# A change to a kernel

A Trainium2 kernel in raw Bass. Each change is traced through the code before it is run; then its result is given, and at the end why.

## The inputs

From the reference program:

~~~python
kernel_name = 'mk_conv_seq_d4_conv_nhwc768_r2_fec910'
~~~

The reference program's inputs, by name, type and shape:

~~~text
x: float32 [2, 64, 64, 384]
L0_conv_w1: float32 [2, 8, 48, 48]
L0_conv_b1: float32 [2, 8, 48]
L0_conv_w2: float32 [2, 8, 48, 48]
L0_conv_b2: float32 [2, 8, 48]
L1_conv_w1: float32 [2, 8, 48, 48]
L1_conv_b1: float32 [2, 8, 48]
L1_conv_w2: float32 [2, 8, 48, 48]
L1_conv_b2: float32 [2, 8, 48]
L2_conv_w1: float32 [8, 48, 48, 2]
L2_conv_b1: float32 [8, 48, 2]
L2_conv_w2: float32 [8, 48, 48, 2]
L2_conv_b2: float32 [8, 48, 2]
L3_conv_w1: float32 [2, 8, 48, 48]
L3_conv_b1: float32 [2, 8, 48]
L3_conv_w2: float32 [2, 8, 48, 48]
L3_conv_b2: float32 [2, 8, 48]
~~~

## The kernel

This version passes the check below. Parts that the changes do not touch are left out, as marked.

~~~python
import numpy as np
B, H, W, C = 2, 64, 64, 384
NB = 8
BS = C // NB
P = 128
NT = C // P
HP = H // 2
KW = W // 2 + 1
Q = 64
TOK = H * W
MODES = KW * H
BANK = 512
# ... lines 13 to 19 left out
PASS_GROUPS = len(GROUPS)
# ... lines 21 to 25 left out
STEPS = 2 * PASS_STEPS
ALL_STEPS = B * STEPS
ALL_GROUPS = PASSES * PASS_GROUPS
STEP_COLS = 2 * H * max(GROUPS)
ITEMS = 2 * PASS_GROUPS
# ... lines 31 to 37 left out
Y_SLOTS = 3
# ... lines 39 to 45 left out
A_ROUNDS, C_ROUNDS = ALL_STEPS + 6, ALL_STEPS + L3_LAG + 3
# ... lines 47 to 69 left out
def order():
    o = [("S1", 0, v) for v in range(S1_UNITS)]
    for r in range(A_ROUNDS):
        if r < ALL_STEPS:
            o += [("S2", r)]
        if 0 <= r - 4 < ALL_STEPS:
# ... lines 76 to 82 left out
        if 0 <= r - 1 < ALL_STEPS:
# ... lines 84 to 86 left out
        if 0 <= r - 2 < ALL_STEPS:
# ... lines 88 to 96 left out
        if 0 <= r - ALL_STEPS - 4 < 2:
            o += [("CF", 0, r - ALL_STEPS - 4)]
# ... lines 99 to 102 left out
    for z in range(1, ITEMS + 2):
        if z < ITEMS:
            o += [("H1", z, 0), ("H1", z, 1)]
        if z < ITEMS:
            if 2 <= z + 1 < ITEMS:
# ... lines 108 to 111 left out
        if z < ITEMS:
            o += [("H1", z, 2), ("H1", z, 3)]
            if 2 <= z + 1 < ITEMS:
# ... lines 115 to 117 left out
        if z < ITEMS:
            o += [("H2", z, 1)]
    for r in range(C_ROUNDS):
        if r < ALL_STEPS:
# ... lines 122 to 124 left out
        if 0 <= r - L3_LAG < ALL_STEPS:
            o += [("3L3", r - L3_LAG)]
        if r < ALL_STEPS:
# ... lines 128 to 131 left out
        if 0 <= r - L3_LAG < ALL_STEPS:
            o += [("4L3", r - L3_LAG)]
        if 0 <= r - L3_LAG - 1 < ALL_STEPS:
# ... lines 135 to 144 left out
        self.vec, self.act, v, a = {}, {}, 0, 0
# ... lines 146 to 219 left out
def build(nc, x, consts, fwd_c_dram, inv_c_dram, conv_w3, conv_w4, conv_bias, l1_w3, l1_bias, l1_q, l1_e, l1_t,
# ... lines 221 to 229 left out
    with ctx:
        def sb(name, n):
            return ctx.enter_context(nc.sbuf_tensor(name, [P, n], F32))
        def sem(name):
            return ctx.enter_context(nc.semaphore(name))
# ... lines 235 to 314 left out
        def y(m, side):
            n = 2 * 2 * H * GROUPS[m // 2]
            at = m % Y_SLOTS * 4 * STEP_COLS + side * n
            return RX[0:FOLD_ROWS + 1, at:at + n].rearrange("p (t k a h) -> p t k a h", t=2, a=2, h=H)
        def plane(m, side, a):
            return y(m, side)[:, :, :, a]
        def in_region(region, at, sizes):
            views = []
            for n in sizes:
                views.append(region[:, at:at + n])
                at += n
            return views
        fwd_c = RF[0:FOLD_ROWS + 1, :]
        uv0, uv1, v3, v4, inv_c = in_region(RG, 0, [4 * N, 4 * N, V3, V4, INV])
        assert 8 * N + V3 + V4 + INV <= G_COLS
        an1, s_sum0, s_sum1 = in_region(RG, G_COLS, [PAIRS * N] * 3)
        assert 3 * PAIRS * N <= G_COLS
        an0, kf0, c0, c1 = in_region(RX, b_at, [PAIRS * N, PAIRS * N, N, N])
        assert Y_SLOTS * 4 * STEP_COLS <= BM_AT and b_at + 2 * PAIRS * N + 2 * N <= BM_AT + BM_SLOTS * BM_COLS
        kf1, r0, r1 = in_region(RD, 0, [PAIRS * N] * 3)
        assert 3 * PAIRS * N <= (D_SLOTS + TURN_SLOTS) * TURN_COLS
        raw0, s0, s1 = in_region(RA, 0, [PAIRS * N] * 3)
        assert 3 * PAIRS * N <= A_SLOTS * STEP_COLS
        rc0, rc1 = in_region(RN, W3 + W4 + NB, [N, N])
        assert W3 + W4 + NB + 2 * N <= AN_SLOTS * MODES
        fwd_c_view = fwd_c.rearrange("p (t f m r) -> p t f m r", t=2, f=2, r=P)
        inv_c_view = inv_c.rearrange("p (m f c) -> p m f c", m=2, f=2)
        v3_view = v3.rearrange("p (s g r) -> p s g r", s=2, r=ROWS)
        v4_view = v4.rearrange("p (b r) -> p b r", r=HALF)
        def by_pair(a):
            return a.rearrange("p (g n) -> p g n", n=N)
        uv = [a.rearrange("p (f t n) -> p f t n", f=2, t=2) for a in (uv0, uv1)]
        cos_part = [c0, c1]
        cos_sum = [rc0, rc1]
        kf = [by_pair(a) for a in (kf0, kf1)]
        result = [a.rearrange("p (t s n) -> p t s n", t=2, s=2) for a in (r0, r1)]
        an = [by_pair(a) for a in (an0, an1)]
        raw = by_pair(raw0)
        s_of = [a.rearrange("p (f g n) -> p f g n", f=2, g=2) for a in (s0, s1)]
        s_sum = [a.rearrange("p (f g n) -> p f g n", f=2, g=2) for a in (s_sum0, s_sum1)]
        prep, prep_at, at = {}, {}, 0
        for name, n in (("va0", NB // 2 * BS), ("va1", NB // 2 * BS), ("vn0", NB // 2 * BS), ("vn1", NB // 2 * BS),
                        ("vas", NB // 2 * BS), ("vad", NB // 2 * BS), ("vns", NB // 2 * BS), ("vnd", NB // 2 * BS),
                        ("v", V3), ("q0", NB * ROWS), ("q1", NB * ROWS), ("q", NB * ROWS),
                        ("e0", NB * BS), ("e1", NB * BS), ("d", NB * BS), ("e", NB * BS),
                        ("t0", NB * BS), ("t1", NB * BS), ("w4", V4)):
            prep[name] = RG[:, at:at + n]
            prep_at[name] = at
            at += n
        assert at <= 2 * G_COLS
        psum = ctx.enter_context(nc.psum_tensor("psum", [P, UNITS * UNIT], F32))
        def unit(key):
            at = plan.unit[key] % UNITS * UNIT
            return psum[:, at:at + UNIT]
        def banks(key):
            return unit(key).rearrange("p (a n) -> p a n", a=2)
        filled = sem("filled")
        vec_emptied = sem("vec_emptied")
        act_emptied = sem("act_emptied")
        dft_w_loaded = sem("dft_w_loaded")
        consts_loaded = sem("consts_loaded")
        lambda_set = sem("lambda_set")
        pads_zeroed = sem("pads_zeroed")
        x_loaded = [sem(f"x_loaded{k}") for k in range(X_PARTS)]
        stage_stored = [sem(f"stage_stored{s}") for s in range(STAGE_SLOTS)]
        first_stage_stored = [sem(f"first_stage_stored{k}") for k in range(X_PARTS)]
        bm_loaded = [sem(f"bm_loaded{s}") for s in range(BM_SLOTS)]
        turned_stored = [sem(f"turned_stored{s}") for s in range(TURN_SLOTS)]
        g_loaded = [sem(f"g_loaded{s}") for s in range(2)]
        prep_loaded = sem("prep_loaded")
        prep_zeroed = sem("prep_zeroed")
        prep_step = sem("prep_step")
        prep_stored = sem("prep_stored")
        conv_loaded = [sem(f"conv_loaded{n}") for n in range(3)]
        conv_signed = sem("conv_signed")
        fwd_loaded = sem("fwd_loaded")
        mix_loaded = sem("mix_loaded")
        folded = sem("folded")
        updated = sem("updated")
        modes_stored = [sem(f"modes_stored{s}") for s in range(A_SLOTS)]
        flipped_stored = [sem(f"flipped_stored{s}") for s in range(AN_SLOTS)]
# ... lines 396 to 401 stand in the diff
        s_folded = sem("s_folded")
        s_joined = sem("s_joined")
        result_stored = [sem(f"result_stored{b}") for b in range(B)]
        modes_loaded = [sem(f"modes_loaded{s}") for s in range(C_SLOTS)]
        update_loaded = [sem(f"update_loaded{s}") for s in range(R_SLOTS)]
        out_stored = [sem(f"out_stored{s}") for s in range(OUT_SLOTS)]
        def wait_filled(eng, key):
            eng.wait_ge(filled, plan.unit[key] + 1)
        def wait_emptied(eng, key):
            if key in plan.vec:
                eng.wait_ge(vec_emptied, plan.vec[key])
            if key in plan.act:
                eng.wait_ge(act_emptied, plan.act[key])
        def wait_modes_stored(eng, s):
            eng.wait_ge(modes_stored[s % A_SLOTS], 32 * (s // A_SLOTS + 1))
        def wait_last_modes_stored(eng):
            for s in range(ALL_STEPS - A_SLOTS, ALL_STEPS):
                wait_modes_stored(eng, s)
        def wait_stage_stored(eng, p, k):
            m = p * X_PARTS + k
            halves = sum(n % STAGE_SLOTS == m % STAGE_SLOTS for n in range(min(m + 1, X_PARTS)))
            eng.wait_ge(stage_stored[m % STAGE_SLOTS], 64 * (m // STAGE_SLOTS + 1) - 32 * halves)
            if p == 0:
                eng.wait_ge(first_stage_stored[k], 32)
        def wait_bm_loaded(eng, e):
            eng.wait_ge(bm_loaded[e % BM_SLOTS], 16 * (e // BM_SLOTS + 1))
        def wait_turned_stored(eng, e):
            eng.wait_ge(turned_stored[e % TURN_SLOTS], 64 * (e // TURN_SLOTS + 1))
        def g_uses(p):
            return sum(16 * (8 if m == 2 * PASSES - 1 else 1) for m in range(p % 2, p + 1, 2))
        def wait_flipped_stored(eng, p, g):
            m = p * PASS_PAIRS + g
            eng.wait_ge(flipped_stored[m % AN_SLOTS], 16 * (m // AN_SLOTS + 1))
        def spectrum_rows(b):
            c0 = b * BS + (b >= NB // 2)
            return slice(c0, c0 + BS)
        def updates_a(s):
            return s + 1
        def c_updates():
            counts, k = {}, ALL_STEPS
            for r in range(ALL_STEPS + L3_LAG):
                if r == 0:
                    for s in (0, 1):
                        k += 1
                        counts["J", s] = k
                if r + 2 < ALL_STEPS:
                    k += 1
                    counts["J", r + 2] = k
                if r < ALL_STEPS:
                    k += 1
                    counts["L2", r] = k
                if r >= L3_LAG:
                    k += 1
                    counts["L3", r - L3_LAG] = k
            return counts
        c_count = c_updates()
        def wait_updated_c(eng, *key):
            eng.wait_ge(updated, c_count[key])
        def edges_of(s):
            return 2 if step_of(s)[0] == 0 else 0
        def stage_views(p, k, x):
            at = (4 * k + x) * X_HP
            return (rows_along_w[p, at:at + X_HP].rearrange("y q r -> q y r"),
                    stage(p, k)[x * HP:(x + 1) * HP].rearrange("q (y r) -> q y r", r=PASS_ROWS))
        block = ctx.enter_context(nc.Block())
        @block.sync
        def _(sp):
            first, n_first = const_at["dft_w"]
            assert first == 0
            sp.dma_start(const[:, 0:n_first], consts[:, 0:n_first]).then_inc(dft_w_loaded, 16)
            def load_x(p, k):
                sp.dma_start(X(k), x[p, k]).then_inc(x_loaded[k], 16)
            def store_stage(p, k, parts):
                wait_emptied(sp, ("S1", p, 2 * k))
                wait_emptied(sp, ("S1", p, 2 * k + 1))
                for x in range(parts):
                    dst, src = stage_views(p, k, x)
                    sp.dma_start(dst, src).then_inc(stage_stored[(p * X_PARTS + k) % STAGE_SLOTS], 16)
            def load_bm(e):
                p, q, _, _ = group_of(e)
# ... lines 482 to 491 left out
            def wait_g_free(p):
# ... lines 493 to 496 left out
                elif p in (4, 5):
                    wait_filled(sp, ("CI", ITEMS - 1, 1))
# ... lines 499 to 528 left out
            def load_y(m):
                q, i = m // 2, m % 2
                if m >= Y_SLOTS:
                    sp.wait_ge(y_joined, 2 * B * ((m - Y_SLOTS) // 2 + 1))
# ... lines 533 to 535 left out
                loaded = y_loaded[m % Y_SLOTS]
# ... lines 537 to 542 left out
                at = m % Y_SLOTS * 4 * STEP_COLS
# ... lines 544 to 577 left out
                    k = r - first_transform_round(p)
                    if 0 <= k < X_PARTS:
                        store_stage(p, k, 4)
                        if p + 1 < PASSES:
                            load_x(p + 1, k)
                e = (r + 4) // 2
                if r % 2 == 0 and BM_SLOTS <= e < ALL_GROUPS:
                    wait_filled(sp, ("S2", 2 * (e - BM_SLOTS) + 1))
                    load_bm(e)
                for p in range(PASSES - 1):
                    if r == 10 * p + 16:
                        load_g(p)
                if r == 36:
                    sp.wait_ge(zero_stored, 16 * B)
                    for m in range(B):
                        load_y(m)
                if r == 38:
                    load_y(B)
                if r == 41:
                    wait_filled(sp, ("6A", 2, PASS_PAIRS - 1, FLIP_UNITS - 1))
                    sp.dma_start(v3, first_mix).then_inc(mix_loaded, 16)
                    sp.dma_start(v4[0:ROWS], second_mix).then_inc(mix_loaded, 16)
                    sp.dma_start(inv_c, inv_c_dram).then_inc(mix_loaded, 16)
                    for g in range(PASS_PAIRS):
                        wait_flipped_stored(sp, 1, g)
                    load_an(0)
            load_g(PASSES - 1)
            load_y(3)
            wait_filled(sp, ("S4", ALL_STEPS - 1))
            load_conv(1)
            wait_filled(sp, ("6A", PASSES - 1, PASS_PAIRS - 1, FLIP_UNITS - 1))
            for g in range(PASS_PAIRS):
                wait_flipped_stored(sp, PASSES - 1, g)
            load_an(1)
            load_conv(2)
            for z in range(ITEMS - 2):
                wait_filled(sp, ("H1", z, PAIRS - 1))
                load_an(z + 2)
                if z + 4 < ITEMS:
                    load_y(z + 4)
            def load_step(s):
                q, g, k0, nk = step_of(s)
                i = s // STEPS
                if s >= C_SLOTS:
                    wait_filled(sp, ("TC", s - C_SLOTS))
                dst = modes_c(s).rearrange("p (k a h) -> p k a h", a=2, h=H)
                for b in range(2):
                    sp.dma_start(dst[b * HALF:b * HALF + BS], spectrum[i, spectrum_rows(2 * g + b), k0:k0 + nk]
                                 ).then_inc(modes_loaded[s % C_SLOTS], 16)
                if s >= R_SLOTS:
                    wait_updated_c(sp, "J", s - R_SLOTS)
                sp.wait_ge(result_stored[i], 48 * (q + 1))
                dst = update_c(s).rearrange("p (a n) -> p a n", a=2)
                n0, cols = k0 * H, nk * H
                for b in range(2):
                    upper = g // 2
                    c0 = (2 * g + b) * BS - upper * (FOLD - 1)
                    rows = slice(b * HALF, b * HALF + BS)
                    for a in range(2):
                        sp.dma_start(dst[rows, a], update[i, a ^ upper, c0:c0 + BS, n0:n0 + cols]
                                     ).then_inc(update_loaded[s % R_SLOTS], 16)
            sp.wait_ge(y_joined, 2 * ITEMS)
            for r in range(-5, C_ROUNDS):
                if r + 5 < ALL_STEPS:
                    load_step(r + 5)
                e = (r - L3_LAG - 4) // 2
                if r % 2 == 0 and 0 <= e < ALL_GROUPS:
                    for part in range(2):
                        wait_emptied(sp, ("5C", e, part))
                    store_turned(ALL_GROUPS + e)
                for p in range(PASSES):
                    if p < PASSES - 1 and r == 10 * p + 15:
                        load_g(PASSES + p)
                    elif p == PASSES - 1 and r == 10 * p + 11:
                        load_g_part(PASSES + p, 0)
            load_g_part(2 * PASSES - 1, 1)
        @block.gpsimd
        def _(pool):
            def store_an(p, g):
                wait_emptied(pool, ("6A", p, g, FLIP_UNITS - 1))
# ... lines 658 to 663 stand in the diff
                nc.gpsimd.memset(pad, 0.0).then_inc(pads_zeroed, 1)
            zeros = RN[0:KW, 0:2 * H]
            nc.gpsimd.memset(zeros, 0.0).then_inc(zero_set, 1)
            pool.wait_ge(zero_set, 1)
            for i in range(B):
                pool.dma_start(spectrum[i, FOLD].rearrange("k a h -> k (a h)"), zeros).then_inc(zero_stored, 16)
            for k in range(X_PARTS):
                wait_emptied(pool, ("S1", 0, 2 * k))
                wait_emptied(pool, ("S1", 0, 2 * k + 1))
                for x in range(2, 4):
                    dst, src = stage_views(0, k, x)
                    pool.dma_start(dst, src).then_inc(first_stage_stored[k], 16)
            nc.gpsimd.memset(prep["w4"][0:ROWS], 0.0).then_inc(prep_zeroed, 1)
            nc.gpsimd.memset(prep["v"], 0.0).then_inc(prep_zeroed, 1)
            for r in range(A_ROUNDS):
                s = r - 3
                if 0 <= s < ALL_STEPS:
                    i, (q, g, k0, nk) = s // STEPS, step_of(s)
                    stored = modes_stored[s % A_SLOTS]
                    src = modes_a(s).rearrange("p (k a h) -> p k a h", a=2, h=H)
                    pool.wait_ge(updated, updates_a(s))
                    for b in range(2):
                        pool.dma_start(spectrum[i, spectrum_rows(2 * g + b), k0:k0 + nk], src[b * HALF:b * HALF + BS]
                                       ).then_inc(stored, 16)
                if r == PREP_ROUND + 1:
                    pool.wait_ge(prep_step, PREP_STEPS)
                    pool.dma_start(first_mix, prep["v"]).then_inc(prep_stored, 16)
                    pool.dma_start(second_mix, prep["w4"][0:ROWS]).then_inc(prep_stored, 16)
                for p in range(PASSES - 1):
# ... lines 693 to 701 stand in the diff
                    wait_emptied(pool, ("CI", z, t))
                for sign in range(2):
                    dst = update[b, sign, 0:FOLD, n0:n0 + n].rearrange("(t p) n -> p t n", t=2)
                    pool.dma_start(dst, result[b][0:FOLD_ROWS, :, sign, 0:n]).then_inc(result_stored[b], 16)
                last = update[b, :, FOLD:FOLD + 1, n0:n0 + n].rearrange("s c n -> c s n")
                pool.dma_start(last, result[b][FOLD_ROWS:FOLD_ROWS + 1, 1, :, 0:n]).then_inc(result_stored[b], 16)
            for p in range(PASSES):
                for k in range(X_PARTS):
                    wait_emptied(pool, ("6C", p, 2 * k))
                    wait_emptied(pool, ("6C", p, 2 * k + 1))
                    pool.dma_start(out[p, k], out_slot(p, k)).then_inc(out_stored[(p * X_PARTS + k) % OUT_SLOTS], 16)
            for s in range(OUT_SLOTS):
                pool.wait_ge(out_stored[s], 16 * (PASSES * X_PARTS // OUT_SLOTS))
        @block.tensor
        def _(pe):
            def take(key):
                at = plan.unit[key]
                if at >= UNITS:
                    wait_emptied(pe, plan.order[at - UNITS])
                return unit(key)
            def s1(p, v):
                key, k = ("S1", p, v), v // 2
                if v % 2 == 0:
                    pe.wait_ge(x_loaded[k], 16 * (p + 1))
                bank = take(key)
                n = 2 * PASS_C
                for to in range(2):
                    at = (to * X_HP // 2 + v % 2 * 2) * PASS_C
                    for j in range(2):
                        rows = slice(j * HALF, (j + 1) * HALF)
                        mm = nc.tensor.matmul(bank[to * HALF:(to + 1) * HALF, j * BANK:j * BANK + n], dft_w[rows],
                                              X(k)[rows, at:at + n], start=True, stop=True)
                mm.then_inc(filled, 1)
            def prep_product():
                bank = take(("PR",))
                pe.wait_ge(prep_step, PREP_OPERANDS)
                for b in range(NB):
                    mm = nc.tensor.matmul(bank[0:ROWS, b * BS:(b + 1) * BS], prep["q"][0:BS, b * ROWS:(b + 1) * ROWS],
                                          prep["e"][0:BS, b * BS:(b + 1) * BS], start=True, stop=True)
                mm.then_inc(filled, 1)
            def s2(s):
                key, e = ("S2", s), s // PASS_PAIRS
                _, g, k0, nk = step_of(s)
                bank = take(key)
                if s == 0:
                    pe.wait_ge(consts_loaded, 16)
                if s % PASS_PAIRS == 0:
                    wait_bm_loaded(pe, e)
                cols = slice(g % PASS_PAIRS * ROWS, (g % PASS_PAIRS + 1) * ROWS)
                for k in range(nk):
                    at, of = (max(k - 1, 0), k + 1 if k < 2 else 0) if k0 == 0 else (k, 0)
                    mm = nc.tensor.matmul(bank[0:ROWS, k * P:(k + 1) * P], Bm(e)[:, at, cols], dft_h[:, of * P:(of + 1) * P],
                                          start=True, stop=True)
                mm.then_inc(filled, 1)
            def mix_first(key, layer, n, src):
                _, g, _, nk = step_of(n)
                bank = take(key)
                src = src.rearrange("p (k a h) -> p k a h", a=2, h=H)
                for a in range(2):
                    for b in range(2):
                        rows = slice(b * HALF, b * HALF + BS)
                        dst = bank[0:ROWS, b * BANK:b * BANK + nk * H].rearrange("p (k h) -> p k h", h=H)
                        mm = nc.tensor.matmul(dst, w3[layer][rows, a, g], src[rows, :, a], start=a == 0, stop=a == 1)
                mm.then_inc(filled, 1)
            def mix_second(key, layer, n, slot, first):
                _, g, _, nk = step_of(n)
                bank = take(key)
                wait_emptied(pe, first)
                for a in range(2):
                    for b in range(2):
                        mm = nc.tensor.matmul(bank[b * HALF:(b + 1) * HALF, a * BANK:a * BANK + nk * H],
                                              w4[layer][0:ROWS, g, b, a],
                                              hidden(slot)[0:ROWS, b * N:b * N + nk * H],
                                              start=True, stop=True)
                mm.then_inc(filled, 1)
            def turn(key, n, src):
                nk = step_of(n)[3]
                bank = take(key)
                for k in range(nk):
                    mm = nc.tensor.transpose(bank[:, k * P:k * P + ROWS], src[0:ROWS, k * P:(k + 1) * P],
# ... lines 782 to 1109 left out
        def _(vec):
# ... lines 1111 to 1114 left out
            def fold(re, im):
# ... lines 1116 to 1120 left out
                nc.vector.tensor_tensor(zr[:, :, 1:H], re[:, :, 1:H], re[:, :, H - 1:0:-1], ALU.add)
# ... lines 1122 to 1125 left out
            def add_to(modes, s, src, edges, edge_scale):
# ... lines 1127 to 1130 left out
                k = slice(edges, nk)
                if edges:
                    fold(src[:, 0, 0:edges], src[:, 1, 0:edges])
                last = nc.vector.tensor_tensor(m[:, :, k], m[:, :, k], src[:, :, k], ALU.add)
                if edges:
                    vec.wait_ge(folded, folds_done)
                    for a in range(2):
                        z = folds[0:ROWS, a * edges * H:(a + 1) * edges * H].rearrange("p (k h) -> p k h", h=H)
                        last = nc.vector.scalar_tensor_tensor(out=m[:, a, 0:edges], in0=z, scalar=edge_scale,
                                                              in1=m[:, a, 0:edges], op0=ALU.mult, op1=ALU.add)
                updates += 1
                if edges:
                    fold_added = updates
                last.then_inc(updated, 1)
            def shrink(key, n, slot):
                dst, src = o_views(key, n, slot)
                vec.wait_ge(act_emptied, plan.act[key])
                nc.vector.scalar_tensor_tensor(out=dst, in0=src, scalar=LAMBDA / 64 if key[0] == "S4" else LAMBDA, in1=dst, op0=ALU.add, op1=ALU.min
                                               ).then_inc(vec_emptied, 1)
            def join(s):
                vec.wait_ge(modes_loaded[s % C_SLOTS], 32 * (s // C_SLOTS + 1))
                vec.wait_ge(update_loaded[s % R_SLOTS], 64 * (s // R_SLOTS + 1))
                add_to(modes_c(s), s, update_c(s), edges_of(s), 1.0)
            def step(ins):
                nonlocal steps
                steps += 1
                ins.then_inc(prep_step, 1)
            def after_steps():
                vec.wait_ge(prep_step, steps)
            def blocks(name, r, n=P):
                return prep[name][0:n].rearrange("p (b r) -> p b r", r=r)
            def prepare_q():
                vec.wait_ge(prep_loaded, 64)
                q0, q1, q = (blocks(n, ROWS, BS) for n in ("q0", "q1", "q"))
                step(nc.vector.tensor_tensor(q[:, :, 0:HALF], q0[:, :, 0:HALF], q1[:, :, 0:HALF], ALU.add))
                step(nc.vector.tensor_tensor(q[:, :, HALF:], q0[:, :, HALF:], q1[:, :, HALF:], ALU.subtract))
            def prepare_e():
                step(nc.vector.tensor_tensor(prep["e"][0:BS], prep["e0"][0:BS], prep["e1"][0:BS], ALU.subtract))
                for x0, x1, total, diff in (("va0", "va1", "vas", "vad"), ("vn0", "vn1", "vns", "vnd")):
                    step(nc.vector.tensor_tensor(prep[total], prep[x0], prep[x1], ALU.add))
                    step(nc.vector.tensor_tensor(prep[diff], prep[x0], prep[x1], ALU.subtract))
            def halve_q():
                after_steps()
                q = blocks("q", ROWS, BS)
                step(nc.vector.tensor_scalar(q[:, :, 0:BS], q[:, :, 0:BS], 0.5, None, ALU.mult))
                step(nc.vector.tensor_scalar(q[:, :, HALF:], q[:, :, HALF:], 0.5, None, ALU.mult))
            def finish_e():
                step(nc.vector.scalar_tensor_tensor(out=prep["e"][0:BS], in0=prep["e"][0:BS], scalar=0.5,
                                                    in1=prep["d"][0:BS], op0=ALU.mult, op1=ALU.add))
                assert steps == PREP_OPERANDS
                step(nc.vector.tensor_tensor(prep["t0"][0:ROWS], prep["t0"][0:ROWS], prep["t1"][0:ROWS], ALU.add))
            def halve_v():
                vec.wait_ge(prep_zeroed, 2)
                v = prep["v"].rearrange("p (s g r) -> p s g r", s=2, r=ROWS)
                vas, vad, vns, vnd = (blocks(n, BS) for n in ("vas", "vad", "vns", "vnd"))
                for s, lo, part in ((0, 0, vas), (0, HALF, vad), (1, 0, vnd), (1, HALF, vns)):
                    step(nc.vector.tensor_scalar(v[:, s, :, lo:lo + BS], part, 0.5, None, ALU.mult))
            def halve_t():
                after_steps()
                step(nc.vector.tensor_scalar(prep["t0"][HALF:ROWS], prep["t0"][HALF:ROWS], 0.5, None, ALU.mult))
            def finish_prep(key):
                wait_filled(vec, key)
                after_steps()
                w4_new = blocks("w4", HALF, ROWS)
                low, up = w4_new[:, 0:NB // 2, 0:BS], w4_new[:, NB // 2:, 1:BS + 1]
                src = unit(key)[0:ROWS, 0:NB * BS].rearrange("p (b c) -> p b c", c=BS)
                nc.vector.tensor_copy(low, src[:, 0:NB // 2])
                nc.vector.tensor_copy(up, src[:, NB // 2:]).then_inc(vec_emptied, 1)
                vec.wait_ge(vec_emptied, plan.vec[key])
                t = blocks("t0", BS, ROWS)
                step(nc.vector.tensor_tensor(low, low, t[:, 0:NB // 2], ALU.add))
                step(nc.vector.tensor_tensor(up, up, t[:, NB // 2:], ALU.add))
                assert steps == PREP_STEPS
            def sign(layer):
                vec.wait_ge(conv_loaded[layer], 64 if layer == 0 else 48)
                part = w3[layer][:, 1, :, 0:BS]
                nc.vector.tensor_scalar(part, part, -1.0, None, ALU.mult).then_inc(conv_signed, 1)
                if layer == 0:
                    whole = conv_at[0][0:ROWS, W3:W3 + W4]
                    nc.vector.tensor_scalar(whole, whole, 1 / 64, None, ALU.mult).then_inc(conv_signed, 1)
# ... lines 1211 to 1228 stand in the diff
                                            ).then_inc(y_joined, 1)
            def fold_s(z):
                vec.wait_ge(vec_emptied, plan.vec["H2", z, 1])
                n = GROUPS[z // 2] * H
                for f, op in enumerate((ALU.add, ALU.subtract)):
                    nc.vector.tensor_tensor(s_of[z % 2][:, f, :, 0:n], raw[:, 0:2, 0:n], raw[:, 2:4, 0:n], op
                                            ).then_inc(s_folded, 1)
            def join_s(q):
                vec.wait_ge(s_folded, 2 * B * (q + 1))
                n = GROUPS[q] * H
                for d, op in enumerate((ALU.add, ALU.subtract)):
                    for f in range(2):
                        nc.vector.tensor_tensor(s_sum[d][:, f, :, 0:n], s_of[0][:, f, :, 0:n], s_of[1][:, f, :, 0:n], op
                                                ).then_inc(s_joined, 1)
            nc.vector.memset(small[:, 0:1], -LAMBDA).then_inc(lambda_set, 1)
            nc.vector.memset(small[:, 1:2], -LAMBDA / 64).then_inc(lambda_set, 1)
            for key in plan.order:
                stage = key[0]
                if key not in plan.vec:
                    continue
                if stage == "S1":
                    wait_stage_free(vec, key)
                    wait_filled(vec, key)
                    copy(*s1_views(key, 1)).then_inc(vec_emptied, 1)
                    if key == ("S1", 0, S1_UNITS - 1):
                        sign(0)
                elif stage == "PR":
                    finish_prep(key)
                elif stage == "S4":
                    _, s = key
                    shrink(key, s, s % 2)
                    vec.wait_ge(vec_emptied, plan.vec[key])
                    add_to(modes_a(s), s, shrunk(s % 2, step_of(s)[3]), edges_of(s), 0.5)
                    if s == 2:
                        prepare_q()
                    elif s == 3:
                        prepare_e()
                    elif s == 4:
                        halve_q()
                    elif s == 5:
                        finish_e()
                    elif s == 6:
                        halve_v()
                    elif s == 7:
                        halve_t()
                elif stage == "TA":
                    _, s = key
                    e = s // PASS_PAIRS
                    if e >= D_SLOTS:
                        wait_filled(vec, ("5A", e - D_SLOTS, 1))
# ... lines 1279 to 1288 stand in the diff
                    elif s == ALL_STEPS - 1:
                        join_images(1)
                elif stage in ("5A", "5C"):
                    at = 0 if stage == "5A" else ALL_GROUPS
                    wait_turn_free(vec, at + key[1])
                    wait_filled(vec, key)
                    copy(*s5_views(key, 1, at)).then_inc(vec_emptied, 1)
                elif stage == "6A":
                    wait_an_free(vec, key)
# ... lines 1298 to 1307 stand in the diff
                elif stage == "CF":
                    _, z, h = key
                    n = GROUPS[z // 2] * H
                    vec.wait_ge(act_emptied, plan.act[key])
                    src = banks(key)[:, 1, 0:n]
                    nc.vector.tensor_tensor(kf[z % 2][:, h, 0:n], cos_part[h][:, 0:n], src, ALU.subtract)
                    nc.vector.tensor_tensor(kf[z % 2][:, 2 + h, 0:n], cos_part[h][:, 0:n], src, ALU.add
                                            ).then_inc(vec_emptied, 1)
# ... lines 1316 to 1323 stand in the diff
                    n = GROUPS[q] * H
                    r = shrunk(h, GROUPS[q]).rearrange("p (a n) -> p a n", a=2)
                    if z == 0 and h == 0:
                        wait_last_modes_stored(vec)
                    if z > 0 and h == 0:
                        vec.wait_ge(s_folded, 2 * z)
                    vec.wait_ge(act_emptied, plan.act[key])
                    nc.vector.scalar_tensor_tensor(out=raw[:, 2 * h:2 * h + 2, 0:n], in0=banks(key)[:, :, 0:n], scalar=LAMBDA,
                                                   in1=r, op0=ALU.add, op1=ALU.min).then_inc(vec_emptied, 1)
                    if h == 1:
                        fold_s(z)
                        if b == 1:
                            join_s(q)
                        if z == 1:
                            sign(1)
                            sign(2)
# ... lines 1340 to 1349 stand in the diff
                    n = GROUPS[q] * H
                    rows = slice(0, FOLD_ROWS + h)
                    if q > 0 and h == 0:
                        vec.wait_ge(result_stored[b], 48 * q)
                    if z == 0 and h == 0:
                        for e in (ALL_GROUPS - 2, ALL_GROUPS - 1):
                            wait_turned_stored(vec, e)
                    vec.wait_ge(act_emptied, plan.act[key])
                    src = banks(key)[rows, 1, 0:n]
                    nc.vector.tensor_tensor(result[b][rows, h, 0, 0:n], cos_sum[h][rows, 0:n], src, ALU.subtract)
                    nc.vector.tensor_tensor(result[b][rows, h, 1, 0:n], cos_sum[h][rows, 0:n], src, ALU.add
                                            ).then_inc(vec_emptied, 1)
                    if h == 0 and z % 2 == 0 and z + 4 < ITEMS:
                        join_images(z + 4)
                    elif h == 0 and z % 2 == 1 and z + 5 < ITEMS:
                        sum_planes(z + 5)
                elif stage == "4L2":
                    _, s = key
                    if s == 0:
                        join(0)
                        join(1)
                    shrink(key, s, 0)
                    if s + 2 < ALL_STEPS:
                        join(s + 2)
                    vec.wait_ge(vec_emptied, plan.vec[key])
                    add_to(modes_c(s), s, shrunk(0, step_of(s)[3]), edges_of(s), 0.5)
                elif stage == "4L3":
                    _, s = key
                    shrink(key, s, 1)
                    vec.wait_ge(vec_emptied, plan.vec[key])
                    add_to(modes_c(s), s, shrunk(1, step_of(s)[3]), 0, None)
                elif stage == "6C":
                    wait_out_free(vec, key)
                    wait_filled(vec, key)
                    copy(*s6c_views(key, 1)).then_inc(vec_emptied, 1)
def places():
    return np.concatenate([np.arange(FOLD), C - np.arange(1, FOLD + 1)])
def in_places(w1, b1, w2, b2):
    at = places().reshape(NB, BS)
    block, inner = at[:, 0] // BS, at % BS
    def matrix(w):
        return np.stack([w[:, b][:, i][:, :, i] for b, i in zip(block, inner)], 1)
    def vector(b1):
        return np.stack([b1[:, b][:, i] for b, i in zip(block, inner)], 1)
    return matrix(w1), vector(b1), matrix(w2), vector(b2)
def lay_out_conv(w1, b1, w2, b2):
    w1, b1, w2, b2 = in_places(w1, b1, w2, b2)
    w3 = np.zeros((2, HALF, 2, PAIRS, ROWS), np.float32)
    w4 = np.zeros((ROWS, PAIRS, 2, 2, HALF), np.float32)
    bias = np.zeros((ROWS, NB), np.float32)
    for b in range(NB):
        for a, first, second in ((0, 0, 1), (1, 1, 0)):
            w3[b % 2, 0:BS, a, b // 2, 0:BS] = w1[first, b]
            w3[b % 2, 0:BS, a, b // 2, HALF:] = w1[second, b]
            lo = a * HALF
            w4[lo:lo + BS, b // 2, b % 2, 0, 0:BS] = w2[first, b]
            w4[lo:lo + BS, b // 2, b % 2, 1, 0:BS] = w2[second, b]
            bias[lo:lo + BS, b] = b1[a, b]
            w4[BS, b // 2, b % 2, a, 0:BS] = b2[a, b]
    bias[BS] = 1.0
    return w3.reshape(P, -1), w4.reshape(ROWS, -1), bias
def lay_out_hartley(w1, b1, w2, b2):
    w1, b1, w2, b2 = in_places(w1, b1, w2, b2)
    first = np.zeros((2, 2, 2, HALF, PAIRS, BS), np.float32)
    bias = np.zeros((ROWS, NB), np.float32)
    q = np.zeros((2, BS, NB, ROWS), np.float32)
    e = np.zeros((3, BS, NB, BS), np.float32)
    t = np.zeros((2, ROWS, NB, BS), np.float32)
    for b in range(NB):
        for n in range(2):
            lo = b // (NB // 2)
            first[0, n, b % 2, lo:lo + BS, b // 2] = w1[n, b]
            first[1, n, b % 2, 0:BS, b // 2] = w1[n, b]
            for r in (0, HALF):
                q[n, :, b, r:r + BS] = w2[n, b].T
            e[n, :, b] = w2[n, b]
            t[n, HALF:, b] = w2[n, b]
        bias[0:BS, b], bias[HALF:, b] = b1[0, b], b1[1, b]
        q[0, :, b, BS] = b2[0, b]
        t[0, BS, b] = b2[1, b]
# ... lines 1430 to 1473 left out
~~~

## The check

Each version is built for the chip and then run in the instruction-level simulator with its race detector on. The run must end, and the outputs must be finite and agree with the reference within bounds. A version can fail by a data race, a semaphore race, a deadlock, NaN or inf, wrong values, a read of memory that it has not written, or a refusal by the build. The simulator fills memory that was never written with NaN and refuses most reads of bytes that still belong to an earlier tile. The race detector takes semaphore waits and drains, with what follows from them, as order. Queue order serves between TensorE's matmuls and transposes, except in the row-tile case below; on another engine it does not order a compute instruction's write after an earlier compute instruction's read, whatever the distance. It also counts as data races, when nothing orders them, two engines on one PSUM bank and 32-partition quadrant, reads included; two matmuls from different row tiles of one tiling mode into one bank and quadrant; and two Pool instructions in which different Q7 cores both read or both write the same 16 partitions, the cores being counted from each operand's start partition. A wait on an engine's compute instruction covers its earlier compute instructions. Most reads of SBUF or PSUM bytes last written under another tensor's name are refused, padding included.

## Change 1, to the kernel above

~~~diff
--- before.py
+++ after.py
@@ -396,6 +396,7 @@
         zero_stored = sem("zero_stored")
         zero_set = sem("zero_set")
         y_loaded = [sem(f"y_loaded{s}") for s in range(Y_SLOTS)]
+        sides_summed = sem("sides_summed")
         y_summed = sem("y_summed")
         y_joined = sem("y_joined")
         an_loaded = [[sem(f"an_loaded{b}{half}") for half in range(2)] for b in range(2)]
@@ -658,6 +659,11 @@
                 c0 = p % 2 * PASS_C + g * (PASS_C // 2)
                 pool.dma_start(flipped[p // 2, c0:c0 + PASS_C // 2], AN(p, g)
                                ).then_inc(flipped_stored[(p * PASS_PAIRS + g) % AN_SLOTS], 16)
+            def sum_sides(m):
+                pool.wait_ge(y_loaded[m % Y_SLOTS], 96 * (m // Y_SLOTS + 1))
+                for a in range(2):
+                    nc.gpsimd.tensor_tensor(plane(m, 0, a), plane(m, 0, a), plane(m, 1, 1 - a), ALU.add
+                                            ).then_inc(sides_summed, 1)
             for m in range(STAGE_SLOTS):
                 at = STAGE_AT + m * STAGE_COLS
                 pad = RX[:, at:at + STAGE_COLS].rearrange("p (m r) -> p m r", r=ROWS)[:, :, BS:HALF]
@@ -693,9 +699,15 @@
                     if r == flip_round(p) + FLIP_UNITS:
                         for g in range(PASS_PAIRS):
                             store_an(p, g)
+                if r in (ALL_STEPS - 1, ALL_STEPS):
+                    sum_sides(r - ALL_STEPS + 1)
+            sum_sides(2)
             for g in range(PASS_PAIRS):
                 store_an(PASSES - 1, g)
+            sum_sides(3)
             for z in range(ITEMS):
+                if z + 4 < ITEMS:
+                    sum_sides(z + 4)
                 q, b = z // 2, z % 2
                 n0, n = sum(GROUPS[:q]) * H, GROUPS[q] * H
                 for t in range(2):
@@ -1211,18 +1223,13 @@
                     vec.wait_ge(conv_signed, 2)
                 part = w4[layer][HALF:ROWS, :, :, 0]
                 nc.vector.tensor_scalar(part, part, -1.0, None, ALU.mult).then_inc(conv_signed, 1)
-            def sum_sides(m):
-                vec.wait_ge(y_loaded[m % Y_SLOTS], 96 * (m // Y_SLOTS + 1))
-                for a in range(2):
-                    nc.vector.tensor_tensor(plane(m, 0, a), plane(m, 0, a), plane(m, 1, 1 - a), ALU.add
-                                            ).then_inc(y_summed, 1)
             def sum_planes(m):
-                vec.wait_ge(y_summed, 4 * m + 2)
+                vec.wait_ge(sides_summed, 2 * m + 2)
                 for f, op in enumerate((ALU.add, ALU.subtract)):
                     nc.vector.tensor_tensor(plane(m, 1, f), plane(m, 0, 0), plane(m, 0, 1), op).then_inc(y_summed, 1)
             def join_images(z):
                 q, d = z // 2, z % 2
-                vec.wait_ge(y_summed, 8 * (q + 1))
+                vec.wait_ge(y_summed, 4 * (q + 1))
                 for f in range(2):
                     dst = uv[d][0:FOLD_ROWS + 1, f, :, 0:GROUPS[q] * H].rearrange("p t (k h) -> p t k h", h=H)
                     nc.vector.tensor_tensor(dst, plane(2 * q, 1, f), plane(2 * q + 1, 1, f), (ALU.add, ALU.subtract)[d]
@@ -1279,10 +1286,8 @@
                     wait_filled(vec, key)
                     copy(*turn_views(key, 0)).then_inc(vec_emptied, 1)
                     if s == ALL_STEPS - 5:
-                        sum_sides(0)
                         sum_planes(0)
                     elif s == ALL_STEPS - 4:
-                        sum_sides(1)
                         sum_planes(1)
                     elif s == ALL_STEPS - 2:
                         join_images(0)
@@ -1298,10 +1303,8 @@
                     wait_filled(vec, key)
                     copy(*s6a_views(key, 1)).then_inc(vec_emptied, 1)
                     if key == ("6A", PASSES - 1, 0, 1):
-                        sum_sides(2)
                         sum_planes(2)
                     elif key == ("6A", PASSES - 1, 1, 1):
-                        sum_sides(3)
                         sum_planes(3)
                     elif key == ("6A", PASSES - 1, 1, 3):
                         join_images(2)
@@ -1316,8 +1319,6 @@
                     if h == 0 and 1 < z < ITEMS - 1:
                         if z % 2 == 0:
                             join_images(z + 1)
-                        elif z + 2 < ITEMS:
-                            sum_sides(z + 2)
                 elif stage == "H2":
                     _, z, h = key
                     q, b = z // 2, z % 2
@@ -1340,10 +1341,8 @@
                     if z > 0 and h == 0 and z + 3 < ITEMS:
                         if z % 2 == 0:
                             sum_planes(z + 3)
-                        else:
-                            sum_sides(z + 3)
-                            if z == 1:
-                                sum_planes(4)
+                        elif z == 1:
+                            sum_planes(4)
                 elif stage == "CI":
                     _, z, h = key
                     q, b = z // 2, z % 2
~~~

### Trace

**Step 1. The diff, in order.**
- Semaphores: adds `sides_summed`.
- Pool helpers: adds `sum_sides(m)`. It waits on `y_loaded[m % 3]`, does two in-place `tensor_tensor` adds into `plane(m, 0, a)` from `plane(m, 1, 1 - a)` (region `RX`, SBUF), and increments `sides_summed` by 1 each.
- Pool program: sides(0) and sides(1) at rounds `ALL_STEPS - 1` and `ALL_STEPS`. Sides(2) comes after the loop. Sides(3) comes after the `store_an(PASSES - 1, g)` loop. Sides(z + 4) opens each trip of the `z` loop with `z + 4 < ITEMS`.
- Vector: `sum_sides` is removed. `sum_planes` now waits `sides_summed >= 2m + 2`, and `join_images` waits `y_summed >= 4(q + 1)`.
- Vector TA, 6A, CF and H2 branches: the calls to `sum_sides` go, and the calls to `sum_planes` and `join_images` stay.

**Step 2. Operands of the new Pool instruction.** `plane` is a view of `RX[0:FOLD_ROWS + 1, ...]`, an fp32 SBUF region starting at partition 0. The pattern is t, k, h after the partition. No PSUM is touched, so the operands' memory is legal for the engine. All three operands start at partition 0, so each Q7 core keeps its own 16 partitions. The instruction for a=0 writes plane (0,0) and reads (1,1). The one for a=1 writes (0,1) and reads (1,0). Those four planes are disjoint, so the pair needs no order.

**Step 3. Do the planes race between Pool and Vector?** `sum_planes(m)` writes `plane(m, 1, f)`, which Pool reads. Its wait is `sides_summed >= 2m + 2`. Pool issues m in the order 0, 1, 2, 3, 4..., two increments each, so for m=0 the value is 2, for m=3 it is 8, and for m=5 it is 12. Both Pool adds of m are covered. That wait closes both the read-after-write on side 0 and the write-after-read on side 1.

**Step 4. Do the counts of `y_summed` add up?** Only `sum_planes` increments it now, by 2 per m. For q=0, m=0 and 1 give 4. For q=1, m=0..3 give 8. The formula `4 * (q + 1)` matches, given that planes are issued in ascending m. The old wait `4 * m + 2` already required that order.

**Step 5. `y_loaded` and reuse of a slot.** `load_y(m)` for m >= 3 waits `y_joined >= 4 * ((m - 3) // 2 + 1)`. For m=3 and m=4 this is 4 (joins 0 and 1), and for m=6 it is 8. A join of item m-3's group follows planes(m-3), which follow Pool's sides(m-3). So the overwrite is ordered behind Pool's reads, and a third multiple of 96 cannot arrive before the second is consumed.

**Step 6. Pool rounds with sides(0) and sides(1): can they block?** The constants fit PASS_STEPS=10 and ALL_STEPS=40 (inferred from `10 * p + 16`; the definitions are left out). At r=39 Pool first stores modes for s=36, waiting `updated >= 37`, then runs sides(0), which needs `load_y(0)` from sync round 36. Vector waits for sides(0) after its copy for TA 35. The printed conditions of `order()` fit TA in round s+4 and S4 in round s+2: then S4 36 is in round 38 and TA 35 in round 39. On that reading update 37 is ahead of the wait. The exact lines are left out, so this rests on a likely reading. Sides(1) at r=40 needs `updated >= 38`, one round later on both sides, which is the same balance.

**Step 7. Sides(2).** Pool reaches it after all A rounds, with `load_y(B)`, that is m=2, issued at sync r=38. Vector waits for it at key ("6A", PASSES-1, 0, 1) with `sides_summed >= 6`. Nothing Pool waits for before sides(2) belongs to the last pass's 6A units. This one completes.

**Step 8. Sides(3): what stands before it on Pool?** The program reads:
`sum_sides(2)`
`for g in range(PASS_PAIRS): store_an(PASSES - 1, g)`
`sum_sides(3)`
and `store_an` opens with `wait_emptied(pool, ("6A", p, g, FLIP_UNITS - 1))`. Keys with g=1 exist, so PASS_PAIRS is at least 2 and the loop includes `store_an(PASSES - 1, 1)`. A key with last index 3 also exists, so FLIP_UNITS is at least 4. Pool therefore waits for unit 3 or later of (PASSES-1, 1) to be emptied before it issues sides(3).

**Step 9. What does Vector need to empty that unit?** In queue order Vector meets ("6A", PASSES-1, 1, 1), copies, and calls `sum_planes(3)`, whose first line is `vec.wait_ge(sides_summed, 2 * m + 2)`, i.e. 8. After sides(0), (1) and (2) the semaphore stands at 6. The last two increments come only from Pool's sides(3). Vector stops there, before the copy for ("6A", PASSES-1, 1, 3).

**Step 10. Could unit 3 be emptied without Vector, or before unit 1?** `wait_emptied` adds a `vec_emptied` wait whenever `key in plan.vec`. The Vector loop skips keys outside `plan.vec`, and `join_images(2)` hangs on ("6A", PASSES-1, 1, 3). No other printed call makes join 2: CF with z=2 makes join 3, and CI with z=0 makes join 4. Sync needs `y_joined >= 2 * ITEMS`. So that key is in `plan.vec`. In the old code join 2 waited `y_summed >= 16`, which needs planes 3, issued on the same queue at unit 1. Unit 1 therefore precedes unit 3. If FLIP_UNITS exceeded 4, the last unit would be emptied later still; its definition is left out, but 4 is what the placement of join 2 suggests.

**Step 11. The cycle.** Pool waits for `vec_emptied` at unit (PASSES-1, 1, 3). Vector waits for `sides_summed` 8 at unit (PASSES-1, 1, 1). The increments that would release Vector stand behind Pool's wait. The old Vector code had `sum_sides(3)` right before `sum_planes(3)` on its own queue, waiting only on `y_loaded`, and so did not depend on `store_an`.

**Step 12. Remaining places.** Sides(z + 4) before item z's result stores needs `load_y(z + 4)`, which sync issues after H1 z is filled. For z=0, m=4 needs `y_joined >= 4`, already met. These places are never reached.

**Step 13. Weighing.** Memory order and counts close through `sides_summed`, `y_summed` and `y_joined`. The first fault met is the Pool/Vector wait cycle around `sum_sides(3)`, present on every schedule because both queues are in order. The expected result is a hang in the last pass's flip units.

Verdict before the run: it deadlocks (chance of passing: 4 in 100).

### Result

The version deadlocked.

~~~text
DeadlockException: Deadlock detected!
simulate(): machine quiescent with 19 timeline(s) still parked — deadlock:
  core 0 I-1325: parked on SemWait { wait: SyncWait { sync_type: semaphore, id: 101, ant_name: Some("vec_emptied"), wait_mode: sem_ge_imm, wait_value: Some(191), wait_reg: None }, receive_overhead_ns: 8 }
  core 0 I-3514: parked on SemWait { wait: SyncWait { sync_type: semaphore, id: 156, ant_name: Some("an_loaded10"), wait_mode: sem_ge_imm, wait_value: Some(32), wait_reg: None }, receive_overhead_ns: 12 }
  core 0 I-490: parked on SemWait { wait: SyncWait { sync_type: semaphore, id: 145, ant_name: Some("flipped_stored1"), wait_mode: sem_ge_imm, wait_value: Some(64), wait_reg: None }, receive_overhead_ns: 0 }
  core 0 I-6600: parked on SemWait { wait: SyncWait { sync_type: semaphore, id: 100, ant_name: Some("filled"), wait_mode: sem_ge_imm, wait_value: Some(276), wait_reg: None }, receive_overhead_ns: 8 }
  core 0 I-8346: parked on SemWait { wait: SyncWait { sync_type: semaphore, id: 151, ant_name: Some("sides_summed"), wait_mode: sem_ge_imm, wait_value: Some(8), wait_reg: None }, receive_overhead_ns: 7 }
[cut]
~~~

## Trying a fix

Step 11 found this cycle: I-8346 is Vector at `sides_summed` 8, and I-1325 at `vec_emptied` 191 is likely Pool in `store_an`. The message is cut. The `z` loop repeats the slip: `sum_planes(5)` and `sum_planes(6)` need sums queued behind waits for CI 0 and CI 1.

~~~diff
--- before.py
+++ after.py
@@ -703,10 +703,11 @@
                     sum_sides(r - ALL_STEPS + 1)
             sum_sides(2)
+            sum_sides(3)
             for g in range(PASS_PAIRS):
                 store_an(PASSES - 1, g)
-            sum_sides(3)
+            sum_sides(4)
             for z in range(ITEMS):
-                if z + 4 < ITEMS:
-                    sum_sides(z + 4)
+                if z + 5 < ITEMS:
+                    sum_sides(z + 5)
                 q, b = z // 2, z % 2
                 n0, n = sum(GROUPS[:q]) * H, GROUPS[q] * H
~~~

Sync issues `load_y(3)` before it waits for the last flips, so sides(3) can run before those stores. Sides(5) then precedes the CI 0 wait and sides(6) the CI 1 wait, while the ascending counts stay. The new risk is that Pool waits for `load_y(z + 5)`, hence H1 z + 1, before storing item z. The order likely fills that unit before CI z, but its lines are partly left out. Chance of passing: 87 in 100.

The patched version passed the check.

The pass confirms that the patched order ends with right values and no reported race; it was not run on a chip. It cures the fault and keeps the adds on Pool. No run tested the `z` loop hunk alone. The patch adds order: the last flip stores now wait behind sides(3), and item z's stores behind the load of item z + 5. The try guessed the place of H1 z + 1 before CI z from left-out lines.

## Why change 1 failed

The rule is that a wait may not stand in front of work that the awaited engine needs first. Before the change, `sum_sides(3)` and `sum_planes(3)` shared Vector's queue, so no Pool wait could stand between them.

The same rule decides the `z` loop, where no run of the failing order got that far. `sum_planes(5)` needs 12, and sides(0) to (4) give 10. The old `join_images(4)` at `("CI", 0, 0)` needed planes 5, so Vector reaches those planes first, while sides(5) stood behind Pool's wait for `("CI", 0, 1)`.

A chip would hang too: the cycle is in the kernel's own semaphores, the Trainium skill's PSUM page makes the VectorE queue strict FIFO, and its hang page lists unsatisfiable semaphore waits as a cause. Pool's side follows from its program, where the wait stands before the add.

The trace in hindsight. Steps 8 to 11 decided it, and the printed wait for 8 on `sides_summed` agrees. Step 12 says "These places are never reached", true of this run, but it tested only the load of m=4 and so missed the cycle of `sum_planes(5)` with the `("CI", 0, 1)` wait. One trip on, `sum_planes(6)` at `("CI", 1, 0)` and the wait for `("CI", 1, 1)` form another. Both are absent from the patched version. With 33 modes and `BANK` holding 8 of `H`, at least 5 groups exist, so `ITEMS` is at least 10 and both trips exist. Step 13's "Memory order and counts close" holds, but queue order had these other faults. Step 6 guessed rounds and constants from left-out lines; the parked wait for 8 shows that sides(0) and (1) did not block. Step 10 inferred FLIP_UNITS.

To carry over. When work moves from a consumer's queue to another engine's, check for each moved call whether the waits now ahead of it need an instruction that the consumer issues after its own new wait, and test every trip of the loop, not the first alone.
